# A change to a kernel

A Trainium2 kernel in Tile for eight cores. Each change is traced through the code before it is run; then its result is given, and at the end why.

## The inputs

From the reference program:

~~~python
kernel_name = 'mk_seq_preln_d1_jaxref_r4_86093f'
~~~

The reference program's inputs, by name, type and shape, before any split over the cores:

~~~text
L0_attn_hidden_states: bfloat16 [2, 2048, 256]
L0_attn_Wq: bfloat16 [256, 256]
L0_attn_bq: bfloat16 [256]
L0_attn_Wk: bfloat16 [256, 256]
L0_attn_bk: bfloat16 [256]
L0_attn_Wv: bfloat16 [256, 256]
L0_attn_bv: bfloat16 [256]
L0_attn_Ws: bfloat16 [256, 256]
L0_attn_bs: bfloat16 [256]
L0_ffn_Wg: bfloat16 [256, 8]
L0_ffn_bg: bfloat16 [8]
L0_ffn_W1: bfloat16 [8, 256, 1024]
L0_ffn_b1: bfloat16 [8, 1024]
L0_ffn_W2: bfloat16 [8, 1024, 256]
L0_ffn_b2: bfloat16 [8, 256]
~~~

## The kernel

This version passes the check below.

~~~python
import numpy as np
import concourse.bass as bass
from concourse import mybir
from concourse.masks import make_identity
from concourse.kernels.custom_comms.mesh import tile_mesh_allgather_device
BF = mybir.dt.bfloat16
F32 = mybir.dt.float32
I32 = mybir.dt.int32
AF = mybir.ActivationFunctionType
ALU = mybir.AluOpType
AX = mybir.AxisListType
ET = mybir.EngineType
EPS = 1e-5
LIMIT = 60.0
NE = 8
CAP = 64
def input_shard_spec():
    return {"L0_attn_hidden_states": (None, ("core_a", "core_b", "hbm"), None)}
def kernel(tc, ins, outs):
    nc = tc.nc
    x = ins["L0_attn_hidden_states"]
    out = outs[0]
    V, S, T, G, SY = nc.vector, nc.scalar, nc.tensor, nc.gpsimd, nc.sync
    from contextlib import ExitStack
    es = ExitStack()
    const = es.enter_context(tc.sbuf_pool(name="const", bufs=1))
    work = es.enter_context(tc.sbuf_pool(name="work", bufs=2))
    ppool = es.enter_context(tc.sbuf_pool(name="probs", bufs=4))
    psC = es.enter_context(tc.psum_pool(name="psC", bufs=1))
    psM = es.enter_context(tc.psum_pool(name="psM", bufs=1))
    psS = es.enter_context(tc.psum_pool(name="psS", bufs=3))
    wide, turn, rot = [True], [0], [2]
    def misc(shape, dt=F32):
        turn[0] = (turn[0] + 1) % rot[0]
        if wide[0] and turn[0]:
            return psS.tile(shape, dt, tag="sc", name="scm")
        return psM.tile(shape, dt, tag="m", name="m")
    def score_tile(shape=(128, 2, 512), dt=F32):
        return psS.tile(list(shape), dt, tag="sc", name="sc")
    es.enter_context(tc.manual_schedule(engines={ET.PE, ET.Activation, ET.SP}))
    def after(inst, other, cls=mybir.DependencyClass.NoSync):
        tc.add_manual_dep(
            inst.ins, other.ins.name,
            mybir.DependencyInfo(cls, mybir.DependencyReason.DATA),
            reason="keeps the first exchange ahead")
    wraw = {}
    raws = work.tile([128, 4, 2, 256], BF, tag="h", name="raws", bufs=2)
    xt = [const.tile([128, 2, 256], BF, name=f"xt{b}") for b in range(2)]
    def load_x(b):
        SY.dma_start(out=xt[b][:], in_=x[b].rearrange("(p j) d -> p j d", j=2))
    def load_w(n, eng):
        t = raws[:, len(wraw)]
        eng.dma_start(out=t, in_=ins["L0_attn_" + n].rearrange("(a p) e -> p a e", p=128))
        wraw[n] = t
    load_x(0)
    load_w("Wk", S)
    ident = const.tile([128, 128], BF, name="ident")
    identf = const.tile([128, 128], F32, name="identf")
    make_identity(nc, ident[:])
    KA = const.tile([128, 4, 8, 256], BF, name="KA")
    VA = const.tile([128, 4, 8, 2, 8, 18], BF, name="VA")
    Kg = [KA[:, i] for i in range(4)]
    Vg = [VA[:, i].rearrange("p r j h d -> p r (j h d)") for i in range(4)]
    NK = const.tile([128, 8, 2], F32, name="NK")
    cm = tc.collective(replica_groups=[list(range(8))], shared_outs=Kg + Vg + [NK[:]], sems=9)
    cc = cm.__enter__()
    vraw = const.tile([8, 128], BF, name="vraw")
    V.memset(vraw[:], 0.0)
    for i, n in enumerate(("L0_attn_bq", "L0_attn_bs")):
        G.dma_start(out=vraw[2 * i : 2 * i + 2, :], in_=ins[n].rearrange("(a p) -> a p", p=128))
    load_w("Wv", SY)
    bv_bc = const.tile([128, 256], BF, name="bv_bc")
    SY.dma_start(out=bv_bc[:], in_=ins["L0_attn_bv"][:].partition_broadcast(128))
    load_w("Wq", S)
    load_w("Ws", SY)
    load_x(1)
    hm = np.zeros((128, 20), np.float32)
    for p in range(128):
        hm[p, (p // 16) % 4] = 1.0
    hm[:, 4:12] = np.arange(8)
    for p in range(128):
        hm[p, 12 + p // 16] = 1.0
    hmask = const.tile([128, 20], F32, name="hmask")
    SY.dma_start(out=hmask[:], in_=nc.inline_tensor(hm, name="hm")[:])
    vl = [const.tile([128, 2, 2, 8, 18], BF, name=f"vl{b}") for b in range(2)]
    kl = [const.tile([128, 2, 256], BF, name=f"kl{b}") for b in range(2)]
    for b in range(2):
        V.memset(vl[b][:, :, :, :, 16:18], 1.0)
    hb = const.tile([128, 8], BF, name="hb")
    V.tensor_copy(hb[:], hmask[:, 12:20])
    w1 = const.tile([128, NE, 2, 1024], BF, name="w1")
    w2 = const.tile([128, NE, 8, 256], BF, name="w2")
    vecs = const.tile([128, 128], BF, name="vecs")
    bg_bc = const.tile([128, NE], BF, name="bg_bc")
    wg_bf = const.tile([128, 2, NE], BF, name="wg_bf")
    b2 = const.tile([NE, 256], BF, name="b2")
    pc = np.zeros((128, CAP + 128), np.float32)
    pc[:, :CAP] = np.arange(CAP) + 1
    pc[:, CAP:] = (np.arange(128)[:, None] < np.arange(128)[None, :])
    pcon = const.tile([128, CAP + 128], F32, name="pcon")
    tri = const.tile([128, 128], BF, name="tri")
    one = const.tile([128, 1], BF, name="one")
    V.memset(one[:], 1.0)
    iota = pcon[:, 0:CAP]
    wg = const.tile([128, 2, NE], F32, name="wg")
    def late_loads():
        SY.dma_start(out=vecs[0:64, :], in_=ins["L0_ffn_b1"].rearrange("e (c p) -> (e c) p", p=128))
        SY.dma_start(out=bg_bc[:], in_=ins["L0_ffn_bg"][:].partition_broadcast(128))
        SY.dma_start(out=wg_bf[:], in_=ins["L0_ffn_Wg"].rearrange("(a p) e -> p a e", p=128))
        SY.dma_start(out=b2[:], in_=ins["L0_ffn_b2"][:, :])
        after(G.tensor_copy(wg[:], wg_bf[:]), built[0])
        SY.dma_start(out=pcon[:], in_=nc.inline_tensor(pc, name="pc")[:])
        after(G.tensor_copy(tri[:], pcon[:, CAP:]), built[0])
    def weight_loads(behind):
        for e in range(NE):
            i = SY.dma_start(out=w1[:, e], in_=ins["L0_ffn_W1"][e].rearrange("(a p) f -> p a f", p=128))
            if e == 0:
                after(i, behind, mybir.DependencyClass.Sync)
        for e in range(NE):
            SY.dma_start(out=w2[:, e], in_=ins["L0_ffn_W2"][e].rearrange("(c p) d -> p c d", p=128))
    warm = const.tile([128, 1], F32, name="warm")
    epst = const.tile([128, 1], F32, name="epst")
    V.memset(warm[:], 1.0)
    V.memset(epst[:], EPS)
    S.activation(warm[:], warm[:], AF.Sqrt)
    mhalf = const.tile([128, 1], F32, name="mhalf")
    V.memset(mhalf[:], -0.5)
    def rstd_of(var, tag):
        ve = work.tile([128, 1], F32, tag=tag + "ve", name="ve")
        G.tensor_tensor(ve[:], var, epst[:], ALU.add)
        y = work.tile([128, 1], F32, tag=tag + "y", name="y")
        G.tensor_tensor(y[:], ve[:], mhalf[:], ALU.pow)
        return y
    xnT = [const.tile([128, 2, 256], BF, name=f"xnT{b}") for b in range(2)]
    lns = {}
    def ln_stats(b, j):
        if j == 0:
            lns[b] = work.tile([128, 2, 6], F32, tag="st", name="st")
        V.bn_stats(lns[b][:, j, :], xt[b][:, j, :])
    def ln(b):
        st = lns[b]
        mv = work.tile([128, 2, 2], F32, tag="mv", name="mv")
        for j in range(2):
            V.bn_aggr(mv[:, j, :], st[:, j, :])
        sd = work.tile([128, 2], F32, tag="sd", name="sd")
        rs = work.tile([128, 2], F32, tag="rs", name="rs")
        if b == 0:
            S.activation(sd[:], mv[:, :, 1], AF.Sqrt, bias=epst[:])
            V.reciprocal(rs[:], sd[:])
        else:
            G.tensor_tensor(sd[:], mv[:, :, 1], epst[:].to_broadcast([128, 2]), ALU.add)
            G.tensor_tensor(rs[:], sd[:], mhalf[:].to_broadcast([128, 2]), ALU.pow)
        return mv, rs
    def ln_apply(b, mv, rs):
        xn = work.tile([128, 2, 256], BF, tag="xn", name="xn")
        for j in range(2):
            V.tensor_scalar(xn[:, j, :], xt[b][:, j, :], mv[:, j, 0:1], rs[:, j : j + 1], ALU.subtract, ALU.mult)
        return xn
    def prep_tr(b, xn):
        ps = misc([128, 2, 256], BF)
        for j in range(2):
            for eb in range(2):
                T.transpose(ps[:, eb, j * 128 : (j + 1) * 128], xn[:, j, eb * 128 : (eb + 1) * 128], ident[:])
        (S.copy if b else V.tensor_copy)(xnT[b][:], ps[:])
    def prep_k(b, rts=(0, 1)):
        for rt in rts:
            ps = misc([128, 256])
            for eb in range(2):
                T.matmul(ps[:], wT["Wk"][:, eb, rt * 128 : (rt + 1) * 128], xnT[b][:, eb, :], start=eb == 0, stop=eb == 1)
            V.tensor_copy(kl[b][:, rt, :], ps[:])
    vps = {}
    def prep_v(b):
        ps = misc([128, 2, 256])
        for j in range(2):
            for eb in range(2):
                T.matmul(ps[:, j, :], xnT[b][:, eb, j * 128 : (j + 1) * 128], wT["Wv"][:, eb, :], start=eb == 0, stop=eb == 1)
        vps[b] = ps
    def prep_v_add(b, rt):
        ps = vps[b]
        V.tensor_tensor(vl[b][:, rt, :, :, 0:16], ps[:, :, rt * 128 : (rt + 1) * 128].rearrange("p j (h d) -> p j h d", d=16),
                        bv_bc[:, rt * 128 : (rt + 1) * 128].rearrange("p (h d) -> p h d", d=16).unsqueeze(1).to_broadcast([128, 2, 8, 16]), ALU.add)
    def exchange(i, dst, src):
        inc = cc.remote_dma_broadcast_einops(dst, src, remote_sem=cc.sems[i], repeat="R p f -> S p R f")
        cc.wait_inc(cc.sems[i], inc, acquire=[dst])
    def send_k(b, r):
        exchange(4 * b + r, Kg[2 * b + r], kl[b][:, r, :])
    def send_v(b, r):
        exchange(4 * b + 2 + r, Vg[2 * b + r], vl[b][:, r].rearrange("p j h d -> p (j h d)"))
    qx = {}
    thq = work.tile([128, 4, 2, 128], BF, tag="h", name="thq", bufs=2)
    def proj(n, c):
        ps = misc([128, 2, 128])
        for rt in range(2):
            for eb in range(2):
                T.matmul(ps[:, rt, :], wT[n][:, eb, rt * 128 : (rt + 1) * 128], xnT[c // 2][:, eb, (c % 2) * 128 : (c % 2 + 1) * 128], start=eb == 0, stop=eb == 1)
        return ps
    def prep_s(c):
        ps = proj("Ws", c)
        for rt in range(2):
            S.activation(thq[:, c, rt, :], ps[:, rt, :], AF.Tanh, bias=hbs[:, rt : rt + 1], scale=0.5)
    def prep_q(c):
        ps = proj("Wq", c)
        q1 = work.tile([128, 2, 128], BF, tag="q1", name="q1", bufs=1)
        s1 = work.tile([128, 2, 128], BF, tag="s1", name="s1", bufs=1)
        cs_ = slice(c * 128, (c + 1) * 128)
        for rt in range(2):
            V.tensor_scalar(q1[:, rt, :], ps[:, rt, :], bq[:, rt : rt + 1], None, ALU.add)
        V.tensor_scalar(s1[:], thq[:, c], 0.05, 1.0, ALU.mult, ALU.add)
        V.tensor_tensor(qs[:, :, cs_], q1[:], s1[:], ALU.mult)
    def build_qx(c):
        t = work.tile([128, 2, 4, 128], BF, tag="qx", name="qx", bufs=2)
        for j in range(4):
            last = V.tensor_scalar(t[:, :, j, :], qs[:, :, c * 128 : (c + 1) * 128], hmask[:, j : j + 1], None, ALU.mult)
        qx[c] = t
        return last
    built = []
    qs = const.tile([128, 2, 512], BF, name="qs")
    slow = const.tile([128, 64, 16], BF, name="slow")
    use = const.tile([128, 1], mybir.dt.uint16, name="use")
    V.memset(use[:], 0)
    V.memset(slow[:], 0.0)
    nk = const.tile([128, 2], F32, name="nk")
    got = []
    def guard_norms():
        sq = work.tile([128, 2, 2, 512], BF, tag="h", name="sq", bufs=2)
        ksq, qsq = [sq[:, 0, :, 256 * b : 256 * b + 256] for b in range(2)], sq[:, 1]
        for b in range(2):
            V.tensor_tensor(ksq[b], kl[b][:], kl[b][:], ALU.mult)
        V.tensor_tensor(qsq, qs[:], qs[:], ALU.mult)
        ps = misc([128, 2, 8, 8])
        for rt in range(2):
            for j in range(4):
                T.matmul(ps[:, 0, 4 * rt + j, :], ksq[j // 2][:, rt, (j % 2) * 128 : (j % 2 + 1) * 128], hb[:], start=True, stop=True)
                T.matmul(ps[:, 1, 4 * rt + j, :], qsq[:, rt, j * 128 : (j + 1) * 128], hb[:], start=True, stop=True)
        V.tensor_reduce(nk[:], ps[:].rearrange("p k a h -> p k (a h)"), AX.X, ALU.max)
        inc = cc.remote_dma_broadcast_einops(NK[:], nk[:], remote_sem=cc.sems[8], repeat="R p f -> S p R f")
        cc.wait_inc(cc.sems[8], inc, acquire=[NK[:]])
        cm.__exit__(None, None, None)
    flag = const.tile([1, 1], I32, name="flag")
    def guard_flag():
        g2 = work.tile([128, 2], F32, tag="g2", name="g2")
        got.append(V.tensor_reduce(g2[:], NK[:].rearrange("p r k -> p k r"), AX.X, ALU.max))
        ps = misc([1, 2, 128])
        for k in range(2):
            T.transpose(ps[:, k, :], g2[:, k : k + 1], identf[:])
        m = work.tile([1, 2], F32, tag="gm", name="gm")
        V.tensor_reduce(m[:], ps[:], AX.X, ALU.max)
        V.tensor_scalar(flag[:], m[:, 0:1], m[:, 1:2], (4.0 * LIMIT) ** 2, ALU.mult, ALU.is_le)
    def load_weights():
        load_wgb()
        weight_loads(got[0])
    def slow_rows(qf, scr, g, h, cj):
        p, pT = scr[:, 0].rearrange("p a f -> p (a f)"), scr[:, 1]
        at_ = bass.ds(g * 16 + cj * 8 + h, 1)
        q = qf[:, at_, :].rearrange("p a s -> p (a s)")
        mx = work.tile([128, 4], F32, tag="mx", name="mx", bufs=1)
        def scores(i):
            ps = misc([128, 512])
            T.matmul(ps[:], q, KA[:, bass.ds(g, 1), 2 * i : 2 * i + 2, :].rearrange("p a r f -> p (a r f)"), start=True, stop=True)
            return ps
        for i in range(4):
            V.tensor_reduce(mx[:, i : i + 1], scores(i)[:], AX.X, ALU.max)
        m1 = work.tile([128, 1], F32, tag="m1", name="m1", bufs=1)
        V.tensor_reduce(m1[:], mx[:], AX.X, ALU.max)
        nm = work.tile([128, 1], F32, tag="nm", name="nm", bufs=1)
        V.tensor_scalar(nm[:], m1[:], -0.25, None, ALU.mult)
        for i in range(4):
            S.activation(p[:, i * 512 : (i + 1) * 512], scores(i)[:], AF.Exp, bias=nm[:], scale=0.25)
        for a in range(2):
            pt = misc([128, 8, 128], BF)
            for i in range(8):
                T.transpose(pt[:, i, :], p[:, (8 * a + i) * 128 : (8 * a + i + 1) * 128], ident[:])
            V.tensor_copy(pT[:, 8 * a : 8 * a + 8, :], pt[:])
        ac = misc([128, 17])
        for i in range(16):
            v = VA[:, bass.ds(g, 1), i // 2, i % 2, bass.ds(h, 1), 0:17]
            T.matmul(ac[:], pT[:, i, :], v.rearrange("p a b d -> p (a b d)"), start=i == 0, stop=i == 15)
        rc = work.tile([128, 1], F32, tag="src", name="src", bufs=1)
        V.reciprocal(rc[:], ac[:, 16:17])
        V.tensor_scalar(slow[:, at_, :].rearrange("p a d -> p (a d)"), ac[:, 0:16], rc[:], None, ALU.mult)
    def guard():
        fast = nc.values_load(flag[0:1, 0:1], min_val=0, max_val=1)
        with tc.If(fast == 0):
            V.memset(use[:], 1)
            qf = work.tile([128, 64, 128], BF, tag="h", name="qf", bufs=2)
            scr = work.tile([128, 2, 16, 128], BF, tag="h", name="scr", bufs=2)
            qv = qf[:].rearrange("p (b r c h) s -> p r h b c s", b=2, r=2, c=2)
            for h in range(8):
                for rt in range(2):
                    V.tensor_scalar(qv[:, rt, h], qs[:, rt, :].rearrange("p (b c s) -> p b c s", b=2, c=2), hmask[:, 12 + h : 13 + h], None, ALU.mult)
            with tc.For_i(0, 4) as g:
                with tc.For_i(0, 8) as h:
                    with tc.For_i(0, 2) as cj:
                        slow_rows(qf, scr, g, h, cj)
    slots = [(c, g, j, rt) for c in range(4) for rt in range(2) for g in range(8) for j in range(2)]
    sc_tiles, p_tiles, accs = {}, {}, {}
    def emit_scores(k):
        c, g, j, rt = slots[k]
        ps = score_tile()
        for rg in range(2):
            sl = slice(64 * rg, 64 * rg + 64)
            T.matmul(ps[:, rg, :], KA[sl, 2 * (c // 2) + rt, g, j * 128 : (j + 1) * 128], qx[c][sl, rt, :, :], start=True, stop=True)
        sc_tiles[k] = ps
    def emit_exp(k):
        p = ppool.tile([128, 2, 512], BF, tag="p", name="p")
        S.activation(p[:], sc_tiles.pop(k)[:], AF.Exp, scale=0.25)
        p_tiles[k] = p
    def emit_ctx(k):
        c, g, j, rt = slots[k]
        if k % 32 == 0:
            accs[c] = psC.tile([128, 16, 17], F32, tag="acc", name="acc")
        p = p_tiles.pop(k)
        for rg in range(2):
            for jj in range(4):
                h = rt * 8 + rg * 4 + jj
                T.matmul(
                    accs[c][:, h, :],
                    p[:, rg, jj * 128 : (jj + 1) * 128],
                    VA[:, 2 * (c // 2) + rt, g, j, h - 8 * rt, 0:17],
                    start=(k % 32 == 0 and rg == 0 and jj == 0),
                    stop=(k % 32 == 31 and rg == 1 and jj == 3),
                    skip_group_check=True,
                )
    x2, x2n, x2b, xf, hpre, lg = {}, {}, {}, {}, {}, {}
    xm = const.tile([128, 4, 2, 128], BF, name="xm")
    wt = const.tile([128, 4, NE], F32, name="wt")
    acc = const.tile([128, 4, 256], F32, name="acc")
    sums = {}
    def post_copy(c):
        sums[c] = work.tile([128, 16, 17], F32, tag="xg", name="cs", bufs=1)
        V.tensor_copy(sums[c][:], accs.pop(c)[:])
    def post_norm(c):
        cs = accs.pop(3) if c == 3 else sums.pop(c)
        rc = work.tile([128, 16], F32, tag="rc", name="rc")
        V.reciprocal(rc[:], cs[:, :, 16])
        t = work.tile([128, 16, 16], F32, tag="x2", name="x2")
        V.tensor_tensor(t[:], cs[:, :, 0:16], rc[:].unsqueeze(2).to_broadcast([128, 16, 16]), ALU.mult)
        tf = t[:].rearrange("p h d -> p (h d)")
        sv = slow[:].rearrange("p (b r c h) d -> p b c r (h d)", b=2, r=2, c=2)
        V.copy_predicated(tf.rearrange("p (r x) -> p r x", r=2), use[:].unsqueeze(2).to_broadcast([128, 2, 128]), sv[:, c // 2, c % 2])
        V.tensor_tensor(tf, tf, xt[c // 2][:, c % 2, :], ALU.add)
        x2[c] = tf
        st = work.tile([128, 6], F32, tag="st2", name="st2")
        V.bn_stats(st[:], tf)
        mv = work.tile([128, 1, 2], F32, tag="mv2", name="mv2")
        V.bn_aggr(mv[:, 0, :], st[:])
        rs = rstd_of(mv[:, 0, 1:2], "m")
        n = work.tile([128, 256], F32, tag="x2n", name="x2n", bufs=1)
        V.tensor_scalar(n[:], tf, mv[:, 0, 0:1], rs[:, 0:1], ALU.subtract, ALU.mult)
        x2n[c] = n
        nb = work.tile([128, 256], BF, tag="x2b", name="x2b", bufs=4)
        G.tensor_copy(nb[:], n[:])
        x2b[c] = nb
    def post_tr(c):
        ps = misc([128, 2, 128])
        for eb in range(2):
            T.transpose(ps[:, eb, :], x2n[c][:, eb * 128 : (eb + 1) * 128], identf[:])
        f = work.tile([128, 2, 128], F32, tag="xf", name="xf", bufs=1)
        V.tensor_copy(f[:], ps[:])
        xf[c] = f
    wgb = const.tile([128, NE, 256], BF, name="wgb")
    wgd = nc.dram_tensor("wg_by_expert", [NE, 256], BF)
    def load_wgb():
        ps = misc([NE, 256], BF)
        for eb in range(2):
            T.transpose(ps[:, eb * 128 : (eb + 1) * 128], wg_bf[:, eb, :], ident[:])
        t = work.tile([NE, 256], BF, tag="h", name="wgt", bufs=2)
        V.tensor_copy(t[:], ps[:])
        i = SY.dma_start(out=wgd[:, :], in_=t[:])
        j = SY.dma_start(out=wgb[:], in_=wgd[:, :].partition_broadcast(128))
        after(j, i, mybir.DependencyClass.Sync)
    def gate_mm(c):
        l = work.tile([128, NE], F32, tag="l", name="l")
        if c == 3:
            ps = misc([128, NE])
            for eb in range(2):
                T.matmul(ps[:], xf[c][:, eb, :], wg[:, eb, :], start=eb == 0, stop=eb == 1)
            V.tensor_tensor(l[:], ps[:], bg_bc[:], ALU.add)
        else:
            for e in range(NE):
                d = work.tile([128, 256], F32, tag="gd", name="gd", bufs=1)
                V.scalar_tensor_tensor(d[:], x2n[c][:], 1.0, wgb[:, e, :], ALU.mult, ALU.mult, accum_out=l[:, e : e + 1])
            V.tensor_tensor(l[:], l[:], bg_bc[:], ALU.add)
        m8 = work.tile([128, 8], F32, tag="m8", name="m8")
        V.max(m8[:], l[:])
        nmd = work.tile([128, 1], F32, tag="nmd", name="nmd")
        V.tensor_scalar(nmd[:], m8[:, 0:1], m8[:, 1:2], -0.5, ALU.add, ALU.mult)
        ix = work.tile([128, 8], mybir.dt.uint32, tag="ix", name="ix")
        V.max_index(ix[:], m8[:], l[:])
        fx = work.tile([128, 2], F32, tag="fx", name="fx")
        V.tensor_copy(fx[:], ix[:, 0:2])
        mk = work.tile([128, NE], F32, tag="mk", name="mk")
        V.tensor_scalar(mk[:], hmask[:, 4:12], fx[:, 0:1], None, ALU.is_equal)
        mb = work.tile([128, NE], BF, tag="mb", name="mb")
        V.scalar_tensor_tensor(mb[:], hmask[:, 4:12], fx[:, 1:2], mk[:], ALU.is_equal, ALU.max)
        lg[c] = (l, nmd, mb)
    def gate_act(c):
        l, nmd, mb = lg[c]
        mk = work.tile([128, NE], F32, tag="mkh", name="mkh")
        G.tensor_scalar(mk[:], mb[:], 0.5, None, ALU.mult)
        ex = work.tile([128, NE], F32, tag="ex", name="ex")
        S.activation(ex[:], l[:], AF.Tanh, bias=nmd[:])
        V.scalar_tensor_tensor(wt[:, c], ex[:], 1.0, mk[:], ALU.add, ALU.mult)
    wbs = {}
    def post_b2(c):
        ps = misc([NE, 128])
        T.transpose(ps[:], wt[:, c], identf[:])
        wb = work.tile([NE, 128], BF, tag="wb", name="wb")
        V.tensor_copy(wb[:], ps[:])
        wbs[c] = wb
    def post_b2b(c):
        ps2 = misc([128, 256])
        T.matmul(ps2[:], wbs[c][:], b2[:], start=True, stop=True)
        V.tensor_tensor(acc[:, c], ps2[:], x2[c], ALU.add)
    obs = {}
    ob01 = const.tile([128, 2, 256], BF, name="ob01")
    pk, xg, hs, ST, ys = {}, {}, {}, {}, {}
    cnt = const.tile([1, 3 * NE], F32, name="cnt")
    cmax = const.tile([1, 2], F32, name="cmax")
    fits = const.tile([1, 1], I32, name="fits")
    def pack_rank(c):
        l, nmd, mb = lg[c]
        pp = misc([128, 2, NE])
        ps, ps2 = pp[:, 0], pp[0:1, 1]
        T.matmul(ps, tri[:], mb[:], start=True, stop=True)
        T.matmul(ps2, one[:], mb[:], start=True, stop=True)
        pos = work.tile([128, NE], F32, tag="pos", name="pos")
        V.scalar_tensor_tensor(pos[:], ps, 1.0, mb[:], ALU.add, ALU.mult)
        if c < 3:
            pack_slots(c, pos)
            V.tensor_copy(cnt[:, c * NE : c * NE + NE], ps2)
        else:
            V.tensor_reduce(cmax[:, 1:2], ps2, AX.X, ALU.max)
            V.tensor_scalar(fits[:], cmax[:, 1:2], cmax[:, 0:1], CAP + 0.5, ALU.max, ALU.is_le)
        if c == 2:
            V.tensor_reduce(cmax[:, 0:1], cnt[:], AX.X, ALU.max)
        return pos
    def pack_slots(c, pos):
        P = work.tile([128, NE, CAP], BF, tag="P", name="P", bufs=1)
        V.tensor_tensor(P[:], iota.unsqueeze(1).to_broadcast([128, NE, CAP]), pos[:].unsqueeze(2).to_broadcast([128, NE, CAP]), ALU.is_equal)
        pk[c] = P
    def pack_gather(c, ebs=(0, 1)):
        if 0 in ebs:
            xg[c] = work.tile([128, 2, NE * CAP], BF, tag="xg", name="xg", bufs=1)
        t = xg[c]
        for eb in ebs:
            ps = misc([128, NE * CAP])
            T.matmul(ps[:], x2b[c][:, eb * 128 : (eb + 1) * 128], pk[c][:].rearrange("p e s -> p (e s)"), start=True, stop=True)
            (S.copy if c == 3 and eb else V.tensor_copy)(t[:, eb, :], ps[:])
    Pwb = KA[:, 1, 4:8, :].rearrange("p a f -> p (a f)").rearrange("p (e c s) -> p e c s", e=NE, c=2)
    STb = KA[:, 1, 0:4, :].rearrange("p a f -> p (a f)").rearrange("p (e t) -> p e t", e=NE)
    def pack_weigh(c):
        w = Pwb[:, :, c, :] if c < 2 else work.tile([128, NE, CAP], BF, tag="Pw", name="Pw", bufs=1)[:]
        G.tensor_tensor(w, pk[c][:], wt[:, c].unsqueeze(2).to_broadcast([128, NE, CAP]), ALU.mult)
        return w
    def pack_back(c):
        w = pack_weigh(c)
        ps = misc([128, 4, 128], BF)
        for i in range(4):
            T.transpose(ps[:, i, :], w[:, 2 * i : 2 * i + 2, :].rearrange("p e s -> p (e s)"), ident[:])
        t = work.tile([128, 4, 128], BF, tag="ST", name="ST", bufs=2)
        V.tensor_copy(t[:], ps[:])
        ST[c] = t
    def pack_back_both(h):
        ps = misc([128, 4, 128], BF)
        for i in range(4):
            T.transpose(ps[:, i, :], Pwb[:, 4 * h + i].rearrange("p c s -> p (c s)"), ident[:])
        V.tensor_copy(STb[:, 4 * h : 4 * h + 4, :], ps[:])
    xp, twos = [], []
    last_add = [None]
    def w1_pack(c, e):
        if e == 0:
            if c % 2 == 0:
                two = work.tile([128, NE, 8, 2, CAP], BF, tag="h", name="hs", bufs=2)
                twos.append(two)
                hs[c], hs[c + 1] = two[:, :, :, 0], two[:, :, :, 1]
        if c < 3:
            ps = score_tile((128, 8, CAP)) if e > 5 and c == 2 else misc([128, 8, CAP])
        else:
            if e % 2 == 0:
                xp.append(score_tile((128, 2, 8, CAP)))
            ps = xp[-1][:, e % 2]
        for f in range(8):
            for eb in range(2):
                T.matmul(ps[:, f, :], w1[:, e, eb, f * 128 : (f + 1) * 128], xg[c][:, eb, e * CAP : (e + 1) * CAP], start=eb == 0, stop=eb == 1)
        if c < 3:
            V.tensor_tensor(hs[c][:, e], ps[:], b1T[:, e * 8 : e * 8 + 8].unsqueeze(2).to_broadcast([128, 8, CAP]), ALU.add)
        elif e % 2:
            last_add[0] = V.tensor_tensor(hs[c][:, e - 1 : e + 1].rearrange("p e f s -> p (e f) s"), xp[-1][:].rearrange("p e f s -> p (e f) s"),
                            b1T[:, e * 8 - 8 : e * 8 + 8].unsqueeze(2).to_broadcast([128, 16, CAP]), ALU.add)
    def gelu_pack(c, q, n=4, fs=slice(0, 8)):
        v = hs[c][:, n * q : n * q + n, fs]
        S.activation(v, v, AF.Gelu)
    def w2_pack(c, i):
        ps = misc([128, 256])
        for f in range(8):
            for q in range(2):
                T.matmul(ps[64 * q : 64 * q + 64, :], hs[c][:, 2 * i + q, f, :], w2[:, 2 * i + q, f, :], start=f == 0, stop=f == 7)
        y = work.tile([128, 256], BF, tag="ys", name="ys", bufs=6)
        V.tensor_copy(y[:], ps[:])
        ys[c, i] = y
    def gelu_both(e):
        v = twos[0][:, e]
        S.activation(v, v, AF.Gelu)
    def w2_both(e, then=None):
        ps = misc([128, 256])
        for f in range(8):
            T.matmul(ps[:], twos[0][:, e, f].rearrange("p c s -> p (c s)"), w2[:, e, f, :], start=f == 0, stop=f == 7)
        if then is not None:
            then()
        V.tensor_copy(KA[:, 0, e, :], ps[:])
    def scatter_both():
        ps = score_tile()[:, :, 0:256]
        for e in range(NE):
            for c in range(2):
                sl = slice(64 * c, 64 * c + 64)
                T.matmul(ps[:, c, :], STb[sl, e, :], KA[sl, 0, e, :], start=e == 0, stop=e == NE - 1)
        V.tensor_tensor(ob01[:], ps, acc[:, 0:2], ALU.add)
    sps = {}
    def scatter_mm(c, i):
        if i == 0:
            sps[c] = misc([128, 256])
        T.matmul(sps[c][:], ST[c][:, i, :], ys[c, i][:], start=i == 0, stop=i == 3)
    def scatter(c, first=0):
        for i in range(first, 4):
            scatter_mm(c, i)
        ps = sps[c]
        obs[c] = ob01[:, c] if c < 2 else work.tile([128, 256], BF, tag="ob", name="ob", bufs=2)[:]
        V.tensor_tensor(obs[c], ps[:], acc[:, c], ALU.add)
    useD = const.tile([128, 1], mybir.dt.uint16, name="useD")
    obD = const.tile([128, 3, 256], BF, name="obD")
    V.memset(useD[:], 0)
    G.memset(obD[:], 0.0)
    def dense_rows(c, e, h):
        ce = bass.ds(c * NE + e, 1)
        for hf in range(2):
            ps = misc([128, 4, 128])
            for f in range(4):
                for eb in range(2):
                    fs = slice((4 * hf + f) * 128, (4 * hf + f + 1) * 128)
                    T.matmul(ps[:, f, :], w1[:, bass.ds(e, 1), eb, fs].rearrange("p a f -> p (a f)"),
                             xm[:, bass.ds(c, 1), eb, :].rearrange("p a f -> p (a f)"), start=eb == 0, stop=eb == 1)
            V.tensor_tensor(h[:, 4 * hf : 4 * hf + 4, :], ps[:], b1T[:, bass.ds(e * 8 + 4 * hf, 4)].unsqueeze(2).to_broadcast([128, 4, 128]), ALU.add)
        S.activation(h[:], h[:], AF.Gelu)
        ps = misc([128, 256])
        for f in range(8):
            T.matmul(ps[:], h[:, f, :], w2[:, bass.ds(e, 1), f, :].rearrange("p a f -> p (a f)"), start=f == 0, stop=f == 7)
        a = acc[:, bass.ds(c, 1), :].rearrange("p a f -> p (a f)")
        V.scalar_tensor_tensor(a, ps[:], wt[:].rearrange("p c e -> p (c e)")[:, ce], a, ALU.mult, ALU.add)
    def overflow():
        ok = nc.values_load(fits[0:1, 0:1], min_val=0, max_val=1)
        with tc.If(ok == 0):
            V.memset(useD[:], 1)
            h = ppool.tile([128, 8, 128], BF, tag="p", name="p")
            post_b2(3)
            post_b2b(3)
            for c in range(4):
                ps = misc([128, 2, 128], BF)
                for eb in range(2):
                    T.transpose(ps[:, eb, :], x2b[c][:, eb * 128 : (eb + 1) * 128], ident[:])
                V.tensor_copy(xm[:, c], ps[:])
            with tc.For_i(0, 4) as c:
                with tc.For_i(0, NE) as e:
                    dense_rows(c, e, h)
            V.tensor_copy(obD[:], acc[:, 0:3, :])
            V.tensor_copy(x2[3], acc[:, 3])
            V.memset(wt[:, 3], 0.0)
    every = const.tile([128, 8, 512], BF, name="every")
    late = []
    def send(c):
        if c < 2:
            dst, src = every[:], ob01[:].rearrange("p j d -> p (j d)")
            o = out[0].rearrange("(r p j) d -> p r (j d)", r=8, j=2)
        else:
            if not late:
                late.append(work.tile([128, 2, 8, 256], BF, tag="h", name="every23", bufs=2))
            dst, src = late[0][:, c - 2], obs[c]
            o = out[1].rearrange("(r p j) d -> j p r d", r=8, j=2)[c - 2]
        tile_mesh_allgather_device(tc, dst, src, "R p f -> S p R f", replica_groups=[list(range(8))])
        SY.dma_start(out=o, in_=dst)
    def settle01():
        V.copy_predicated(ob01[:].rearrange("p j d -> p (j d)"), useD[:].to_broadcast([128, 512]), obD[:, 0:2, :].rearrange("p j d -> p (j d)"))
        send(0)
    def settle2():
        after(V.copy_predicated(obs[2], useD[:].to_broadcast([128, 256]), obD[:, 2, :]), last_add[0])
        send(2)
    wT = {}
    def weight_T(n, eng):
        ps = score_tile((128, 2, 256), BF)
        for rb in range(2):
            for eb in range(2):
                T.transpose(ps[:, eb, rb * 128 : (rb + 1) * 128], wraw[n][:, rb, eb * 128 : (eb + 1) * 128], ident[:])
        t = const.tile([128, 2, 256], BF, name=n + "T")
        (S.copy if eng is S else V.tensor_copy)(t[:], ps[:])
        wT[n] = t
    hand = tc.manual_schedule(engines={ET.PE, ET.Activation, ET.SP, ET.DVE, ET.Pool})
    hand.__enter__()
    for j in range(2):
        ln_stats(0, j)
    xn0 = ln_apply(0, *ln(0))
    weight_T("Wk", S)
    S.activation(warm[:], warm[:], AF.Exp)
    ln_stats(1, 0)
    prep_tr(0, xn0)
    ps = misc([128, 8], BF)
    T.transpose(ps[:], vraw[:], ident[0:8, 0:8])
    vT = const.tile([128, 8], F32, name="vT")
    S.copy(vT[:], ps[:])
    weight_T("Wq", S)
    ln_stats(1, 1)
    ln1 = ln(1)
    prep_k(0, (0,))
    send_k(0, 0)
    bq = vT[:, 0:2]
    hbs = const.tile([128, 2], F32, name="hbs")
    V.tensor_scalar(hbs[:], vT[:, 2:4], 0.5, None, ALU.mult)
    weight_T("Ws", S)
    prep_k(0, (1,))
    weight_T("Wv", S)
    xn1 = ln_apply(1, *ln1)
    prep_s(0)
    prep_q(0)
    built.append(build_qx(0))
    prep_v(0)
    prep_v_add(0, 0)
    send_v(0, 0)
    prep_tr(1, xn1)
    for c in range(1, 4):
        prep_s(c)
    send_k(0, 1)
    prep_v_add(0, 1)
    send_v(0, 1)
    hand.__exit__(None, None, None)
    emit_scores(0)
    emit_scores(1)
    late_loads()
    after(G.tensor_copy(identf[:], ident[:]), built[0])
    b1T = const.tile([128, 64], F32, name="b1T")
    def load_b1():
        ps = misc([128, 64], BF)
        T.transpose(ps[:], vecs[0:64, :], ident[0:64, 0:64])
        V.tensor_copy(b1T[:], ps[:])
    bg = {}
    def at(k, f, *a):
        bg.setdefault(k, []).append((f, a))
    at(3, prep_k, 1, (0,))
    at(3, send_k, 1, 0)
    at(5, prep_k, 1, (1,))
    at(5, send_k, 1, 1)
    at(7, prep_v, 1)
    for r in range(2):
        at(7, prep_v_add, 1, r)
        at(7, send_v, 1, r)
    for c in range(1, 4):
        at(7 + 2 * c, prep_q, c)
        at(c * 32 - 6, build_qx, c)
    at(26, load_b1)
    at(17, guard_norms)
    at(22, guard_flag)
    at(22, load_weights)
    at(28, guard)
    for c in range(3):
        k0 = (c + 1) * 32
        at(k0 + 1, post_norm, c)
        at(k0 + 1, gate_mm, c)
        at(k0 + 11, pack_rank, c)
        at(k0 + 12, gate_act, c)
        at(k0 + 13, pack_gather, c, (0,))
        at(k0 + 15, pack_gather, c, (1,))
        w1_at = [k0 + 17 + 2 * e for e in range(NE)]
        if c < 2:
            at(k0 + 34, pack_weigh, c)
            if c:
                at(k0 + 35, pack_back_both, 0)
                at(k0 + 41, pack_back_both, 1)
            at(k0 + 37, post_b2, c)
            at(k0 + 39, post_b2b, c)
        else:
            at(k0 + 16, post_b2, c)
            at(k0 + 21, pack_back, c)
            at(k0 + 27, post_b2b, c)
            w1_at = [k0 + i for i in (17, 19, 23, 25, 29, 31)]
        for e, k in enumerate(w1_at):
            at(k, w1_pack, c, e)
    zero = const.tile([128, 256], BF, name="zero")
    V.memset(zero[:], 0.0)
    def keep_clock(c):
        for i in range(2):
            T.matmul(accs[c][:, 0:16, 0:16], zero[:, 0:128], zero[:], start=False, stop=False, skip_group_check=True)
    def fill_clock(n):
        ps = score_tile((128, 256))
        for i in range(n):
            T.matmul(ps[:], zero[:, 0:128], zero[:], start=i == 0, stop=i == n - 1)
    for c in range(4):
        for k in range(c * 32 + 4, c * 32 + 16, 2):
            if c:
                at(k, keep_clock, c)
    wide[0] = False
    for b in range(64):
        k = 2 * b
        emit_exp(k)
        if b < 63:
            emit_scores(k + 2)
            emit_scores(k + 3)
        emit_exp(k + 1)
        edge = k % 32 == 0
        if b:
            if edge:
                emit_ctx(k - 1)
                post_copy(k // 32 - 1)
        for f, a in bg.get(k, []):
            f(*a)
        if b and not edge:
            emit_ctx(k - 1)
        emit_ctx(k)
        for f, a in bg.get(k + 1, []):
            f(*a)
    emit_ctx(127)
    wide[0] = True
    rot[0] = 4
    post_norm(3)
    for e in range(NE):
        gelu_both(e)
    w1_pack(2, 6)
    w1_pack(2, 7)
    fill_clock(4)
    for e in range(4):
        w2_both(e)
    post_tr(3)
    w2_both(4)
    gate_mm(3)
    gate_act(3)
    for i in range(4):
        gelu_pack(2, i, 2)
    w2_both(5)
    w2_both(6)
    pos3 = pack_rank(3)
    w2_both(7, overflow)
    pack_slots(3, pos3)
    w2_pack(2, 0)
    pack_gather(3)
    scatter_both()
    settle01()
    for e in range(NE):
        w1_pack(3, e)
        if e % 2:
            gelu_pack(3, e // 2, 2)
    w2_pack(2, 1)
    post_b2(3)
    w2_pack(2, 2)
    post_b2b(3)
    w2_pack(2, 3)
    pack_back(3)
    scatter(2)
    settle2()
    for i in range(3):
        w2_pack(3, i)
    scatter_mm(3, 0)
    scatter_mm(3, 1)
    w2_pack(3, 3)
    scatter(3, 2)
    send(3)
    es.close()
~~~

## The check

Each version is built for the chip and then run in the instruction-level simulator with its race detector on. The run must end, and the outputs must be finite and agree with the reference within bounds. A version can fail by a data race, a semaphore race, a deadlock, NaN or inf, wrong values, a read of memory that it has not written, or a refusal by the build. The simulator fills memory that was never written with NaN and refuses most reads of bytes that still belong to an earlier tile. Tile gives a tile its slot at its first write; tiles of one tag take their slots in the order in which the code first writes them, while other ready work may be reordered; a deadlock over slots is found when the kernel is built.

## Change 1, to the kernel above

~~~diff
--- before.py
+++ after.py
@@ -734,9 +734,10 @@
         gelu_pack(2, i, 2)
     w2_both(5)
     w2_both(6)
-    pos3 = pack_rank(3)
-    w2_both(7, overflow)
-    pack_slots(3, pos3)
+    with tc.manual_schedule(engines={ET.PE, ET.Activation, ET.SP, ET.DVE}):
+        pos3 = pack_rank(3)
+        w2_both(7, overflow)
+        pack_slots(3, pos3)
     w2_pack(2, 0)
     pack_gather(3)
     scatter_both()
~~~

### Trace

1. The diff has one hunk. `pos3 = pack_rank(3)`, `w2_both(7, overflow)` and `pack_slots(3, pos3)` move under `tc.manual_schedule(engines={ET.PE, ET.Activation, ET.SP, ET.DVE})`. The outer set was PE, Activation and SP, so only DVE is new. No buffer, bank, semaphore, tag, shape or index is altered. The DVE work pinned to written order is `pos`, the two `cmax`/`fits` writes, everything in `overflow`, the copy to `KA[:, 0, 7, :]`, and the write of `P`.

2. Is the nesting legal? `hand` earlier enters a five-engine set inside the outer three-engine one, emits DVE and Pool work, and exits. The new set is a superset of the outer one in the same manner. `nc.values_load` and `tc.If` in `guard` are already traced under a manual set. The result `pos3` is a plain Python name that is still bound after the `with`. No operand changes, so engine and memory rules are untouched.

3. Are the data edges kept? Written order for DVE is: `pos` from `ps`; `tensor_reduce(cmax[:, 1:2], ps2...)`; `tensor_scalar(fits...)`; the If; the copy of `w2_both`; the `is_equal` into `P`. `cmax[:, 0:1]` is written at k=107 by `pack_rank(2)`. `fits` is written before `values_load` reads it. `P` reads `pos`, which is written first. Each reader follows its writer, and semaphores between engines still come from tracked accesses, as they already do for PE.

4. Can pinning the copy behind the If starve a PSUM slot? The `ps` of `w2_both(7)` is filled before the If and read only after it, so it is live across the whole If. `overflow` makes further `misc` tiles. If `ps` sat in `psM` (bufs=1), the first `psM` tile inside would wait for a copy that now must follow. The position of `turn` decides.

5. Counting `misc` calls at rot 2. Before the loop there are 11: `prep_tr` 2, `vraw` 1, `prep_k` 2, `prep_s` 4, `prep_q` 1, `prep_v` 1. Early loop work gives `prep_k` 2, `prep_v` 1, `prep_q` 3, `load_b1` 1, `guard_norms` 1, `guard_flag` 1 and `load_wgb` 1, so 21. `slow_rows`, its loop body traced once, gives 8+2+1=11, so 32. c=0 gives 1+2+8+2=13. c=1 gives 13 plus two `pack_back_both`, 15. c=2 gives 1+2+6 `w1_pack`+3=12. The total is 72, so `turn` is 0.

6. With rot 4: `w2_both` 0 to 3 take 1,2,3,0; `post_tr(3)` 1; `w2_both(4)` 2; `gate_mm(3)` 3; `w2_both(5)` 0; `w2_both(6)` 1; `pack_rank(3)` 2; `w2_both(7)` 3. `w1_pack(2, 6)`, `w1_pack(2, 7)` and `fill_clock` use `score_tile` and do not count. Turn 3 is nonzero and `wide` is true, so `ps` lies in `psS`, which has three slots.

7. Inside the If: `post_b2` takes 0 (psM); `post_b2b` 1; the four transposes 2,3,0,1; `dense_rows` 2,3,0. The psM predecessor is `w2_both(5)`, whose copy depends only on earlier matmuls. In psS one slot is held and two are left. Slots come from a free pool, and each tile inside is drained by its own DVE op before two more are needed: `post_b2b` by its add, each transpose by its copy, each dense half by its add. No tile inside needs the held slot, so no cycle forms.

8. Does `P` (bufs=1) block? `pk[2]` is read by `pack_gather(2)` at k=109 and 111 and by `pack_weigh(2)` on Pool at 117, all written earlier. Its release never needs a DVE instruction behind the new `P`. `pack_gather(3)`, the reader of the new one, comes later on PE. This closes.

9. Could an unpinned DVE op before the region be stranded? The `wt[:, 3]` write waits on the Tanh and on Pool's `mk`, neither of which depends on the region. The copies of `w2_both` 5 and 6 wait only on PE. The later `settle2` edge to `last_add` points backward in written order.

10. PSUM reads by DVE are still ordered after the matmuls, and the Trainium skill's PSUM page asks for guarding by bank and quadrant; one live tile per bank keeps that. The riskiest item is `ps` held over the If, closed by `return psS.tile(shape, dt, tag="sc", name="scm")` with `bufs=3`. The forecast is that the version passes, with some residue for builder behaviour with DVE pinned across an If.

Verdict before the run: it passes the check (chance of passing: 87 in 100).

### Result

The version deadlocked.

~~~text
concourse.bass_interp.DeadlockException: Deadlock detected!
Tile scm_3178 (needed by I-3171, BassTileConditionalBlock from kernel.py::552) is waiting for a slot of tag 'sc' of pool 'psS' (bufs=3); only 1 of that tag's slots is held (by scm_3148), but this control-flow block can't start until as many are free as its body uses.
If the tiles on a line above must be live at the same time, raise bufs= for their tag or give some of them another tag.
Core 0, ins I-3255, InstTensorCopy from kernel.py::511 deadlocked waiting for instruction I-3171, BassTileConditionalBlock from kernel.py::552 to start in instruction I-3255
Core 0, ins I-3257, InstTensorTensor from kernel.py::440 deadlocked waiting for instruction I-3255, InstTensorCopy from kernel.py::511 to start in instruction I-3257
Core 0, ins I-3260, InstMatmult from kernel.py::498 deadlocked waiting for instruction I-3171, BassTileConditionalBlock from kernel.py::552 to start in instruction I-3260
Core 0, ins I-3260, InstMatmult from kernel.py::498 deadlocked waiting for instruction I-3232, InstMatmult from kernel.py::541 to start in instruction I-3260
Core 0, ins I-3260, InstMatmult from kernel.py::498 deadlocked waiting for instruction I-3194, InstMatmult from kernel.py::560 to start in instruction I-3260
Core 0, ins I-3261, InstMatmult from kernel.py::498 deadlocked waiting for instruction I-3232, InstMatmult from kernel.py::541 to start in instruction I-3261
Core 0, ins I-3261, InstMatmult from kernel.py::498 deadlocked waiting for instruction I-3260, InstMatmult from kernel.py::498 to start in instruction I-3261
Core 0, ins I-3261, InstMatmult from kernel.py::498 deadlocked waiting for instruction I-3194, InstMatmult from kernel.py::560 to start in instruction I-3261
Core 0, ins I-3262, InstMatmult from kernel.py::498 deadlocked waiting for instruction I-32
~~~

## Trying a fix

The message's first line says that the If of `overflow` cannot start because tag `sc` of `psS` has one of its three slots held by `scm_3148`, while the body uses more than are free. That holder is most likely the `ps` of `w2_both(7)`: its reader, the copy I-3255, waits for block I-3171. Recounted, `ps` falls on turn 3, in `psS`. Inside, `post_b2b`, three of the four transposes and two dense tiles take `sc`: six tiles, so the body uses all three slots. Step 7 counted them one at a time, but the block must find all three slots free at its start. `then()` stands before the copy, and adding DVE to the `manual_schedule` line fixed that order. The repair chosen is to drain `ps` before the If. Calling `overflow` after `w2_both(7)` does so with DVE still pinned.

~~~diff
--- before.py
+++ after.py
@@ -737,5 +737,6 @@
     with tc.manual_schedule(engines={ET.PE, ET.Activation, ET.SP, ET.DVE}):
         pos3 = pack_rank(3)
-        w2_both(7, overflow)
+        w2_both(7)
+        overflow()
         pack_slots(3, pos3)
     w2_pack(2, 0)
~~~

The copy into `KA[:, 0, 7, :]` now precedes the If in the pinned DVE order and waits only for matmuls already written, so all three `sc` slots can be free when the block starts. The sequence of `misc` calls and the tile placement stay the same. `fits` is still written first, and `overflow` does not touch `KA`. The remaining risk is another tile held over the block by unpinned work, but the message names only one holder. Chance of passing: 90 in 100.

The patched version passed the check.

The run confirms that `psS` slots stop blocking the build once `overflow()` follows the copy; the patched version was not run on a chip. The patch cures the fault: DVE stays pinned, and the held tile drains first. It gives up only the written place of the block between matmuls and copy. The `then` parameter of `w2_both` is left unused. The message does not say which tile `scm_3148` is. It shows the copy I-3255 waiting for block I-3171, though, and the patch moves only the block behind that copy, so the passing run bears out that the holder was the `ps` of `w2_both(7)`.

## Why change 1 failed

The message gives the rule, here for tag `sc`: this control-flow block can't start until the tag has as many free slots as its body uses. In the passing kernel DVE is not in the manual set at this point. The copy in `w2_both`, whose inputs do not depend on the If, could therefore be ordered ahead of the block although it is written behind it, and that protected the slot. The message prints no count of the block's use, but with one of three slots held and the block still unable to start, that use must be counted as all three.

On a chip. The build stops while the instructions are being ordered, so no program exists and nothing reaches a chip.

The trace in hindsight. Step 7 went wrong: "In psS one slot is held and two are left" and "No tile inside needs the held slot, so no cycle forms." It assumed it was enough that tiles in the If take slots one by one as they drain. An If is scheduled as a discrete unit, so its demand must be met before it starts. Step 7's own list puts six tiles on `psS` (turns 1, 2, 3, 1, 2, 3), enough to use every slot; setting that against a copy written after `then()` would have shown the risk.

Step 4 asked the right question and saw that `ps` lives across the whole If, but its "The position of `turn` decides" was false, since a tile held in `psS` blocks the If as well. Step 10 then closed the riskiest item with `bufs=3`, the very count that falls short.

The `misc` counts of steps 5 and 6 recount correctly (72, then turn 3), and the patched version keeps them. Step 3's data order holds, but it did not consider slots.

To carry over. When a change pins an engine to written order around a Tile If, find tiles filled before the block and not used in it whose last reader is now behind it, and compare the slots left in their tag with what the tiles first written in the block's whole body use, since the block must find those free at its start.
